# A change to a kernel

A Trainium2 kernel in raw Bass. Each change is traced through the code before it is run; then its result is given, and at the end why.

## The inputs

From the reference program:

~~~python
kernel_name = 'mk_seq_postln_d1_jaxref_r8_9eb48a'
~~~

The reference program's inputs, by name, type and shape:

~~~text
L0_attn_hidden_states: float32 [16, 256, 256]
L0_attn_qkv_w: float32 [6144, 256]
L0_attn_out_w: float32 [256, 2048]
L0_attn_gate_w: float32 [2048, 256]
L0_attn_norm_w: float32 [2048]
L0_ffn_gate_w: float32 [256, 64]
L0_ffn_bias: float32 [64]
L0_ffn_w_gate: float32 [64, 256, 96]
L0_ffn_w_up: float32 [64, 256, 96]
L0_ffn_w_down: float32 [64, 96, 256]
L0_ffn_ws_gate: float32 [256, 96]
L0_ffn_ws_up: float32 [256, 96]
L0_ffn_ws_down: float32 [96, 256]
~~~

## The kernel

This version passes the check below. Parts that the changes do not touch are left out, as marked.

~~~python
import concourse.bass as bass
from concourse import mybir
from contextlib import ExitStack
F32 = mybir.dt.float32
F16 = mybir.dt.float16
U32 = mybir.dt.uint32
ALU = mybir.AluOpType
ACT = mybir.ActivationFunctionType
P = 128
SEQS, T, HID = 16, 256, 256
TOK = SEQS * T
HEADS, HD = 32, 64
INNER = HEADS * HD
QH = 4
NQ = HEADS // QH
STEPS = SEQS * NQ
NT = T // P
NC = HID // P
QW, GW, OW = NC * 3 * 256, NC * 256, 2 * HID
PREP = QW + GW + OW
W_SCALE = 1024.0
EPS = 1e-5
EXP, TOPK, GROUPS, TOPG, FF = 64, 6, 8, 4, 96
CAP = 2 * ((2 * 128) * TOPK // EXP)
ROUTE_SCALE = 2.5
PAIRS = EXP // 2
ROW = HID + EXP
BANDS = 112
BAND = 64
NEG = -1e30
REGIONS = 4
# ... lines 32 to 35 left out
OUTBUF = 4
PAIR_W = 2 * 2 * NC * FF + 2 * HID
FIN = 2
FINALS = TOK // P // FIN
# ... lines 40 to 45 stand in the diff
EARLY = 3
def split_ranges(quad):
    n = PARTS if quad < EARLY else 2
    return [(i * (PARTS * PART // n), (i + 1) * (PARTS * PART // n)) for i in range(n)]
# ... lines 50 to 55 stand in the diff
def wait_apart(eng, passed, *waits):
    for sem, v in waits:
        wait(eng, sem, v)
    eng.sem_inc(passed, 1)
class Chain:
    def __init__(self, eng, sem, before, passed=None):
        self.eng, self.sem, self.before, self.n, self.passed = eng, sem, before, 0, passed
# ... lines 63 to 69 left out
def block_kernel(nc, x, xT, wprep, normw, decay, eye, tri, w_router, bias2, w_shared, w_shared_down,
                 w_experts, w_down, slot_consts, out):
    grows = nc.dram_tensor("gather_rows", (TOK, ROW), F32, kind="Internal").ap()
    sums = nc.dram_tensor("sums", (REGIONS * TOK + 3 * P, HID), F32, kind="Internal").ap()
    x1_split = nc.dram_tensor("x1_split", (SEQS, P, 2 * NC * T), F16, kind="Internal").ap()
    x_t = x.rearrange("(b t p) n -> b p t n", t=NT, p=P)
    xT_t = xT.rearrange("(c p) (b n) -> b p c n", p=P, b=SEQS)
    shared_t = sums[0:TOK, :].rearrange("(b t p) n -> b p t n", t=NT, p=P)
    x1_t = sums[TOK:2 * TOK, :].rearrange("(b t p) n -> b p t n", t=NT, p=P)
    rows_t = grows.rearrange("(b t p) n -> b p t n", t=NT, p=P)
    out_t = out.rearrange("(c p k) n -> c p k n", p=P, k=FIN)
    with ExitStack() as ctx:
        def sb(name, shape, dt=F32):
            return ctx.enter_context(nc.sbuf_tensor(f"sb_{name}", shape, dt))
        def sem(name):
            return ctx.enter_context(nc.semaphore(name))
        W = sb("W", [P, 2 * NQ * (QW + GW)], F16)
        Wv = W[:, :].rearrange("p (s q n) -> p s q n", s=2, q=NQ)
        Wo = sb("Wo", [P, 2, NQ, OW], F16)
        stage = sb("stage", [P, 2, PREP])
        D = sb("D", [P, NQ, QH * T])
# ... lines 91 to 94 left out
        xn = sb("xn", [P, NT, HID])
# ... lines 96 to 101 left out
        v32 = [sb(f"v32{i}", [P, NT, QH * HD]) for i in range(2)]
        gt = [sb(f"gt{i}", [P, 2 * T]) for i in range(2)]
        S = sb("S", [P, QH, T + P])
        y32 = sb("y32", [P, 2 * T])
        yh = sb("yh", [P, 2 * T], F16)
        yl = sb("yl", [P, 2 * T], F16)
        sq = sb("sq", [P, 2 * T])
# ... lines 109 to 114 left out
        st6 = sb("st6", [P, 2, FIN, 6])
        mv = sb("mv", [P, FIN, 2])
        vv = sb("vv", [P, FIN])
# ... lines 118 to 120 left out
        fmv = sb("fmv", [P, FACT, FIN, 2])
# ... lines 122 to 129 left out
        wsd = sb("wsd", [FF, HID])
# ... lines 131 to 140 left out
        g8 = sb("g8", [P, NT, 8])
# ... lines 142 to 157 left out
        ids = sb("ids", [EXP, BAND])
        idsg = sb("idsg", [EXP, BAND])
        idss = sb("idss", [EXP, BAND])
        first = sb("first", [EXP, 1])
        slotc = sb("slotc", [EXP, 3 + PAIRS + BAND])
        pick, pairof, region, dummy = (slotc[:, 0:2], slotc[:, 2:2 + PAIRS], slotc[:, 2 + PAIRS:3 + PAIRS],
                                       slotc[:, 3 + PAIRS:3 + PAIRS + BAND])
        bandg = sb("bandg", [EXP, BANDS])
        bands = sb("bands", [EXP, BANDS])
        gidx = sb("gidx", [BANDS, PAIRS], U32)
        sidx = sb("sidx", [BANDS, PAIRS], U32)
        zeros = sb("zeros", [P, HID])
        flat = stage[:, :, :].rearrange("p s n -> p (s n)")
        at = [0]
        def carve(parts, bufs, n):
            at.append(at[-1] + bufs * n)
            return flat[0:parts, at[-2]:at[-1]].rearrange("p (s n) -> p s n", s=bufs)
        xg = carve(BANDS, XRING, ROW)
        wo = carve(BANDS, OUTBUF, HID)
        xgT = carve(P, 2, NC * BANDS).rearrange("p s (c n) -> p s c n", c=NC)
        mhs, mh, mhT = carve(BANDS, 2, FF), carve(BANDS, 2, FF), carve(FF, 2, BANDS)
        W32 = W[:, :].bitcast(F32)
        D1 = D[:, :, :].rearrange("p q n -> p (q n)")
        Wo32 = Wo[:, :, :, :].rearrange("p w q n -> p (w q n)").bitcast(F32)
        in_w, in_d = 8, NQ * QH * T // PAIR_W
        ring = [W32[:, r * PAIR_W:(r + 1) * PAIR_W] for r in range(in_w)]
        ring += [D1[:, r * PAIR_W:(r + 1) * PAIR_W] for r in range(in_d)]
        ring += [Wo32[:, r * PAIR_W:(r + 1) * PAIR_W] for r in range(RING - in_w - in_d)]
        ring_gu = [s[:, 0:4 * NC * FF].rearrange("p (e c n) -> p e c n", e=2, c=NC) for s in ring]
        ring_d = [s[0:FF, 4 * NC * FF:PAIR_W].rearrange("p (e n) -> p e n", e=2) for s in ring]
        late = 2 * in_w * PAIR_W
        units = [xe[:, j, :] for j in range(UNIT_EARLY)]
        units += [W[:, late + j * 2 * NC * T:late + (j + 1) * 2 * NC * T] for j in range(SEQS - 1 - UNIT_EARLY)]
# ... lines 191 to 205 stand in the diff
        s_init = sem("s_init")
        s_tri = sem("s_tri")
        s_nwin, s_nw = sem("s_nwin"), sem("s_nw")
# ... lines 209 to 211 left out
        s_decay = [sem(f"s_decay{i}") for i in range(NQ)]
# ... lines 213 to 243 left out
        s_ugu, s_uact, s_ush = sem("s_ugu"), sem("s_uact"), sem("s_ush")
        s_udn, s_uev = sem("s_udn"), sem("s_uev")
        s_ust = [sem(f"s_ust{i}") for i in range(UEV)]
# ... lines 247 to 249 left out
        s_zero = sem("s_zero")
# ... lines 251 to 255 left out
        s_mgu, s_mhs, s_mh = sem("s_mgu"), sem("s_mhs"), sem("s_mh")
        s_mht, s_mhT = sem("s_mht"), sem("s_mhT")
        s_md, s_wo = sem("s_md"), sem("s_wo")
# ... lines 259 to 271 stand in the diff
            for q in range(NQ):
                step(0, q)
            with eng.Fori(1, SEQS) as b:
                for q in range(NQ):
                    step(b, q)
            for q in range(NQ):
                step(SEQS, q)
        def behind(b):
            return not (isinstance(b, int) and b == 0)
        @block.sync
        def _(sp):
            def load_weights(Q):
                if Q >= 2:
                    sp.wait_ge(s_wl, parts_split(Q - 2, PARTS))
                sp.dma_start(stage[:, Q % 2, :], wprep[Q]).then_inc(s_stage[Q % 2], 16)
            def load_decays(Q):
                sp.dma_start(D[:, Q, :], decay[Q]).then_inc(s_decay[Q], 16)
            sp.dma_start(xs[:, :].rearrange("p (c n) -> p c n", c=NC), xT_t[0]).then_inc(s_xin, 16)
            for i in range(PARTS):
                sp.dma_start(stage[:, 0, i * PART:(i + 1) * PART], wprep[0][:, i * PART:(i + 1) * PART]).then_inc(s_part[i], 16)
            sp.dma_start(nw[:, :], normw).then_inc(s_nwin, 16)
            sp.dma_start(stage[:, 0, PARTS * PART:PREP], wprep[0][:, PARTS * PART:PREP]).then_inc(s_stage[0], 16)
# ... lines 294 to 297 left out
            small = [(ident[:, :], eye), (triu32[:, :], tri), (wr[:, :, :], w_router), (b2[:, :, :], bias2),
                     (wsh[:, :, :], w_shared), (wsd[:, :], w_shared_down), (slotc[:, :], slot_consts)]
            sp.wait_ge(s_x, 1)
            sp.dma_start(xs[:, :].rearrange("p (c n) -> p c n", c=NC), xT_t[1]).then_inc(s_xin, 16)
            load_decays(2)
            for Q in range(3, NQ):
                load_weights(Q)
                load_decays(Q)
                if Q == NQ // 2:
                    for dst, src in small:
                        sp.dma_start(dst, src).then_inc(s_const, 16)
            sp.wait_ge(s_init, 1)
# ... lines 310 to 315 stand in the diff
            def load_tokens(b):
                sp.wait_ge(s_z, b)
                sp.dma_start(xn[:, :, :], x_t[bass.ds(b - 1, 1)].rearrange("o p t n -> (o p) t n")).then_inc(s_xn, 16)
            def store_x1(b):
                sp.wait_ge(s_x1, b)
                sp.dma_start(x1_t[bass.ds(b - 1, 1)].rearrange("o p t n -> (o p) t n"), xr[:, :, 0:HID]).then_inc(s_x1r, 16)
            def store_split(b):
                sp.wait_ge(s_x1l, b)
                sp.dma_start(x1_split[bass.ds(b - 1, 1)].rearrange("o p n -> (o p) n"),
                             x1hl[:, :, :, :].rearrange("p w c n -> p (w c n)")).then_inc(s_x1s, 16)
            def store_rows(b):
                sp.wait_ge(s_w, b)
                sp.dma_start(rows_t[bass.ds(b - 1, 1)].rearrange("o p t n -> (o p) t n"), xr[:, :, :]).then_inc(s_rows, 16)
            with sp.Fori(1, SEQS) as b:
                sp.wait_ge(s_x, b + 1)
                ahead = (b + 1) % SEQS
                sp.dma_start(xs[:, :].rearrange("p (c n) -> p c n", c=NC),
                             xT_t[bass.ds(ahead, 1)].rearrange("o p c n -> (o p) c n")).then_inc(s_xin, 16)
                load_tokens(b)
                store_x1(b)
                store_split(b)
                store_rows(b)
            load_tokens(SEQS)
            def load_unit(j):
                sp.dma_start(units[j].rearrange("p w c n -> p (w c n)"), x1_split[j]).then_inc(s_un[j >= UNIT_EARLY], 16)
            def load_pair(p, r):
                sp.dma_start(ring[r][:, 0:4 * NC * FF], w_experts[p]).then_inc(s_ring[r], 16)
                sp.dma_start(ring[r][0:FF, 4 * NC * FF:PAIR_W], w_down[p]).then_inc(s_ring[r], 16)
            sp.wait_ge(s_x1s, 16 * SEQS)
            for j in range(UNIT_EARLY):
                load_unit(j)
            sp.wait_ge(s_g, STEPS)
            for j in range(UNIT_EARLY, SEQS - 1):
# ... lines 349 to 370 stand in the diff
            def group(dst, terms, **kw):
                for i, (a, m) in enumerate(terms):
                    last = nc.tensor.matmul(dst, a, m, start=(i == 0), stop=(i == len(terms) - 1), **kw)
                return last
# ... lines 375 to 380 left out
            def transposed(b, q, bank, cols):
                for u in range(2):
                    last = group(bank[:, u * T:(u + 1) * T],
# ... lines 384 to 386 left out
            def weights_split(b, q, part):
                if isinstance(b, int) and b == 0:
                    pe.wait_ge(s_wl, parts_split(q, part))
            def project_q(b, q, g):
# ... lines 391 to 393 left out
                wait(pe, s_ve, g)
                transposed(b, q, pA, lambda c: c * 256).then_inc(s_q, 1)
            def project_k(b, q, g):
                weights_split(b, q, 1)
                wait(pe, s_ge, g)
                transposed(b, q, pB, lambda c: PART + c * 256).then_inc(s_k, 1)
            def project_v(b, q, g):
                weights_split(b, q, 2)
                pe.wait_ge(s_qe, g + 1)
                for t in range(NT):
                    last = group(pA[:, t * T:(t + 1) * T],
# ... lines 405 to 407 left out
            def project_gate(b, q, g):
                weights_split(b, q, 3)
                pe.wait_ge(s_ke, g + 1)
                transposed(b, q, pB, lambda c: 3 * PART + c * 256).then_inc(s_g, 1)
            def scores(q, h):
                pe.wait_ge(s_ql, h + 1)
                pe.wait_ge(s_kl, h + 1)
                wait(pe, s_Sm, 2 * h)
# ... lines 416 to 424 left out
            def attention(q, h):
                pe.wait_ge(s_Sm, 2 * h + 2)
                pe.wait_ge(s_ve, h + 1)
                wait(pe, s_sq, h)
# ... lines 429 to 438 left out
            def output(b, q, h):
# ... lines 440 to 442 left out
                for u in range(2):
                    for t in range(NT):
                        for n, (w, y) in enumerate(PASSES):
                            last = nc.tensor.matmul(
                                pO[:, t * HID:(t + 1) * HID], (yh, yl)[y][:, u * T + t * P:u * T + (t + 1) * P],
                                Wo[:, w, q, u * HID:(u + 1) * HID], start=(q == 0 and u == 0 and t == 0 and n == 0),
                                stop=(q == NQ - 1 and u == 1 and n == 2), skip_group_check=True)
                last.then_inc(s_D, 1)
            def piece(b, q, h):
                if q in (1, 2, 3, 5):
                    wait(pe, s_sq, h)
                if q == 1:
                    pe.wait_ge(s_acc, 8 * b)
                    for t in range(NT):
                        last = group(pC[:, t:t + 1], [(acc[:, t * P:(t + 1) * P], ones[:, 0:1])])
                    last.then_inc(s_ss, 1)
                if q == 2:
                    pe.wait_ge(s_x1, b)
                    for t in range(NT):
                        for c in range(NC):
                            last = nc.tensor.transpose(pC[:, c * T + t * P:c * T + (t + 1) * P],
                                                       xr[:, t, c * P:(c + 1) * P], ident[:, :])
                    last.then_inc(s_T, 1)
                if q == 3:
                    pe.wait_ge(s_x1T, b)
                    for t in range(NT):
                        last = group(pC[:, t * EXP:(t + 1) * EXP],
                                     [(x1T[:, c, t * P:(t + 1) * P], wr[:, c, :]) for c in range(NC)])
                    last.then_inc(s_r, 1)
                if q == 5:
                    pe.wait_ge(s_mask, b)
                    nc.tensor.matmul(pC[0:EXP, 0:T], mask[:, 0, :], triu[:, 0:T], start=True, stop=False)
                    nc.tensor.matmul(pC[0:EXP, P:T], mask[:, 1, :], triu[:, 0:P], start=False, stop=True).then_inc(s_cum, 1)
            def unit_gate_up(j):
                if j == 0:
                    pe.wait_ge(s_wshl, 1)
                    pe.wait_ge(s_ve, STEPS)
                if j == 1:
                    pe.wait_ge(s_Sm, 2 * STEPS - 1)
                if j < SEQS - 1:
# ... lines 483 to 499 stand in the diff
            def bank_of_attention(b, q):
                done = {2: s_sse, 3: s_x1T, 4: s_th, 6: s_cume}.get(q)
                if behind(b) and done is not None:
                    pe.wait_ge(done, b)
            def step(b, q):
                g = b * NQ + q
# ... lines 506 to 519 stand in the diff
                    project_k(b, q, g)
                if has(g - 1):
                    scores((q - 1) % NQ, g - 1)
                if has(g - 2):
                    bank_of_attention(b, q)
                    attention((q - 2) % NQ, g - 2)
                if tail:
                    for u in ("g0 g1", "d0 g2")[q].split():
                        unit(u)
                if has(g):
                    project_v(b, q, g)
                    project_gate(b, q, g)
                if has(g - 2):
                    output(b, (q - 2) % NQ, g - 2)
# ... lines 534 to 540 stand in the diff
                    pe.wait_ge(s_tri, 1)
            sequences(pe, step)
            pe.wait_ge(s_ids, 1)
# ... lines 544 to 551 stand in the diff
                wait(pe, s_xgT, p - 1)
                for c in range(NC):
                    last = nc.tensor.transpose(pT[p % 2][:, c * P:c * P + BANDS], xg[:, r, c * P:(c + 1) * P],
                                               ident[0:BANDS, 0:BANDS])
                last.then_inc(s_mT, 1)
            def gate_up(p):
# ... lines 558 to 560 left out
                wait(pe, s_mh, p - 1)
                for c in range(NC):
                    for e in range(2):
                        last = nc.tensor.matmul(pH[p % 2][BAND * e:BAND * e + CAP, 0:2 * FF], xgT[:, p % 2, c, BAND * e:BAND * e + CAP],
                                                ring_gu[r][:, e, c, :], start=(c == 0), stop=(c == NC - 1))
# ... lines 566 to 572 stand in the diff
                wait(pe, s_wo, p - 1)
                for e in range(2):
                    last = nc.tensor.matmul(pDn[p % 2][BAND * e:BAND * e + CAP, 0:HID], mhT[:, p % 2, BAND * e:BAND * e + CAP],
                                            ring_d[p % RING][:, e, :], start=True, stop=True)
                last.then_inc(s_md, 1)
            pe.wait_ge(s_ge, STEPS)
# ... lines 579 to 586 stand in the diff
                    transpose_tokens(p + 1)
                if p < PAIRS:
                    gate_up(p)
                if 1 <= p <= PAIRS:
# ... lines 591 to 596 stand in the diff
                i = Q % 2
                if Q > 0 and 0 in parts:
                    act.wait_ge(s_stage[i], 16 * (Q // 2 + 1))
                for n, (a, z_) in enumerate(split_ranges(Q)):
# ... lines 601 to 604 left out
                    nc.scalar.activation(Wv[:, 0, Q, a:z_], stage[:, i, a:z_], ACT.Copy, scale=W_SCALE).then_inc(s_wh, 1)
# ... lines 606 to 610 left out
                for u in range(2):
                    a = QW + GW + u * HID
                    last = nc.scalar.activation(Wo[:, 0, Q, u * HID:(u + 1) * HID], stage[:, i, a:a + HID],
                                                ACT.Copy, scale=nw[:, 2 * Q + u:2 * Q + u + 1])
                last.then_inc(s_wh, 1)
            def act_q(q, g):
                act.wait_ge(s_q, g + 1)
                wait(act, s_ql, g)
                wait(act, s_S, 2 * (g - 1))
                bank = pA[:, :].rearrange("p (u n) -> p u n", u=2)
                nc.scalar.activation(q32[:, :, :], bank, ACT.Silu, scale=1 / W_SCALE)
                nc.scalar.activation(qh[q % 2][:, :, :], bank, ACT.Silu, scale=1 / W_SCALE).then_inc(s_qe, 1)
            def act_k(q, g):
                act.wait_ge(s_k, g + 1)
                wait(act, s_kl, g)
                bank = pB[:, :].rearrange("p (u n) -> p u n", u=2)
                nc.scalar.activation(k32[:, :, :], bank, ACT.Silu, scale=1 / W_SCALE)
                nc.scalar.activation(kh[q % 2][:, :, :], bank, ACT.Silu, scale=1 / W_SCALE).then_inc(s_ke, 1)
            def act_v(q, g):
                act.wait_ge(s_v, g + 1)
                wait(act, s_C, g - 1)
                nc.scalar.activation(v32[q % 2][:, :, :].rearrange("p t n -> p (t n)"), pA[:, :], ACT.Silu,
                                     scale=1 / W_SCALE).then_inc(s_ve, 1)
            def act_gate(q, g):
                act.wait_ge(s_g, g + 1)
                wait(act, s_y, g - 1)
                nc.scalar.activation(gt[q % 2][:, :], pB[:, :], ACT.Tanh, scale=0.5 / W_SCALE).then_inc(s_ge, 1)
            def act_y(h):
                act.wait_ge(s_y, h + 1)
                wait(act, s_D, h)
                nc.scalar.activation(yh[:, :], y32[:, :], ACT.Copy).then_inc(s_yh, 1)
                wait(act, s_fold, h)
                nc.scalar.activation(sq[:, :], pC[:, :], ACT.Square).then_inc(s_sq, 1)
# ... lines 644 to 650 stand in the diff
                act.wait_ge(s_udn, j + 1)
                wait(act, s_ust[j % UEV], 16 * (j // UEV))
# ... lines 653 to 658 stand in the diff
                if q == 3:
                    act.wait_ge(s_T, b)
                    act.wait_ge(s_x1s, 16 * b)
                    nc.scalar.activation(x1T[:, :, :].rearrange("p c n -> p (c n)"), pC[:, :], ACT.Copy)
                    nc.scalar.activation(x1hl[:, 0, :, :].rearrange("p c n -> p (c n)"), pC[:, :], ACT.Copy).then_inc(s_x1T, 1)
                if q == 4:
                    act.wait_ge(s_r, b)
                    nc.scalar.activation(th[:, :, :].rearrange("p t n -> p (t n)"), pC[:, 0:NT * EXP], ACT.Tanh,
                                         scale=0.5).then_inc(s_th, 1)
            def step(b, q):
                g = b * NQ + q
                if behind(b):
                    piece(b, q)
                early = isinstance(b, int) and b == 0 and q + 1 < EARLY
                if isinstance(b, int) and b == 0 and EARLY <= q + 1 < NQ:
# ... lines 674 to 686 left out
                    if early:
                        split_weights(q + 1, (3, PARTS))
                    act_gate(q, g)
# ... lines 690 to 704 stand in the diff
                bank = pT[p % 2][:, :].rearrange("p (c n) -> p c n", c=4)
                nc.scalar.activation(xgT[:, p % 2, :, :], bank[:, 0:NC, 0:BANDS], ACT.Copy).then_inc(s_xgT, 1)
            def inner(p):
                act.wait_ge(s_mgu, p + 1)
                wait(act, s_mh, p - 1)
                nc.scalar.activation(mhs[:, p % 2, :], pH[p % 2][0:BANDS, 0:FF], ACT.Silu).then_inc(s_mhs, 1)
            def evacuate_inner(p):
                act.wait_ge(s_mht, p + 1)
                wait(act, s_md, p - 1)
                nc.scalar.activation(mhT[:, p % 2, :], pHT[p % 2][0:FF, 0:BANDS], ACT.Copy).then_inc(s_mhT, 1)
            evacuate(0)
            for p in range(PAIRS + 1):
                if p + 1 < PAIRS:
                    evacuate(p + 1)
                if p < PAIRS:
# ... lines 720 to 733 stand in the diff
                i = Q % 2
                for n, (a, z_) in enumerate(split_ranges(Q)):
                    if n not in parts:
# ... lines 737 to 743 left out
                for u in range(2):
                    a = QW + GW + u * HID
                    cols = slice(u * HID, (u + 1) * HID)
                    last = nc.vector.scalar_tensor_tensor(Wo[:, 1, Q, cols], stage[:, i, a:a + HID],
# ... lines 748 to 750 left out
            def gate(q, h):
                dve.wait_ge(s_C, h + 1)
                dve.wait_ge(s_ge, h + 1)
                nc.vector.scalar_tensor_tensor(y32[:, :], gt[q % 2][:, :], 1.0, pC[:, :], ALU.add, ALU.mult).then_inc(s_y, 1)
            def low_y(h):
                dve.wait_ge(s_yh, h + 1)
                nc.vector.tensor_tensor(yl[:, :], y32[:, :], yh[:, :], ALU.subtract).then_inc(s_yl, 1)
# ... lines 758 to 763 left out
            def decayed(b, q, h, u):
                dve.wait_ge(s_S, 2 * h + u + 1)
                if isinstance(b, int) and u == 0 and b == 0:
# ... lines 767 to 772 left out
            def norm_sums(b):
                f = (2 * W_SCALE) ** 2
                dve.wait_ge(s_ss, b)
                nc.vector.tensor_scalar(ssv[:, :], pC[:, 0:NT], f / INNER, f * EPS, ALU.mult, ALU.add).then_inc(s_sse, 1)
            def residual(b):
# ... lines 778 to 791 left out
                nc.vector.tensor_scalar(vv[:, 0:NT], mv[:, 0:NT, 1], EPS, None, ALU.add).then_inc(s_var, 1)
# ... lines 793 to 849 left out
            def unit_product(j):
                dve.wait_ge(s_uact, j + 1)
                nc.vector.tensor_tensor(us[0:FF, j % 2, :], us[0:FF, j % 2, :], uu[0:FF, j % 2, :], ALU.mult).then_inc(s_ush, 1)
# ... lines 853 to 855 left out
            def running_counts(b):
                dve.wait_ge(s_cum, b)
                nc.vector.tensor_scalar(cumb[:, 0:T], pC[0:EXP, 0:T], carry[:, 0:1], None, ALU.add).then_inc(s_cume, 1)
# ... lines 859 to 871 left out
            def step(b, q):
# ... lines 873 to 909 left out
                if has(g - 1):
                    decayed(b, (q - 1) % NQ, g - 1, 0)
                if has(g - 2):
                    low_y(g - 2)
                if has(g - 1):
                    decayed(b, (q - 1) % NQ, g - 1, 1)
                if early:
                    split_weights(q + 1, (3, PARTS))
                if isinstance(b, int) and b == 0 and q == NQ - 1:
# ... lines 919 to 922 left out
                if isinstance(b, int) and b == SEQS and q == 2:
                    nc.vector.memset(wo, 0.0)
            nc.vector.memset(zeros[:, :], 0.0).then_inc(s_init, 1)
# ... lines 926 to 937 left out
            nc.vector.scalar_tensor_tensor(idss[:, :], ids[:, :], region, dummy, ALU.add, ALU.min)
            chain.link(nc.vector.tensor_scalar(idsg[:, :], ids[:, :], float(TOK - 1), None, ALU.min))
            for dst, src in ((bandg, idsg), (bands, idss)):
                for e, (a, z_) in enumerate(((0, BAND), (BAND, BANDS))):
                    last = nc.vector.tensor_scalar(dst[:, a:z_], src[:, 0:z_ - a], pick[:, e:e + 1], None, ALU.mult)
            last.then_inc(s_ids, 1)
# ... lines 944 to 959 stand in the diff
                    wait(dve, s_mht, p - 1)
                    nc.vector.tensor_tensor(mh[:, p % 2, :], mhs[:, p % 2, :], pH[p % 2][0:BANDS, FF:2 * FF],
# ... lines 962 to 971 stand in the diff
                    if i >= FACT:
                        dve.wait_ge(s_fo, i + 1 - FACT)
# ... lines 974 to 997 stand in the diff
            def split_tokens(b):
                at = (b % 2) * (NC * T)
                waits = [(s_xin, 16 * (b + 1))]
                if not (isinstance(b, int) and b < 2):
                    waits.append((s_g, NQ * (b - 1)))
# ... lines 1003 to 1006 left out
            def add_squares(b, q, h):
                pool.wait_ge(s_sq, h + 1)
                wait(pool, s_acc, h)
                nc.gpsimd.tensor_tensor(fold[:, :], sq[:, 0:T], sq[:, T:2 * T], ALU.add).then_inc(s_fold, 1)
# ... lines 1011 to 1013 left out
                else:
                    pool.wait_ge(s_fold, h + 1)
                    nc.gpsimd.tensor_tensor(acc[:, :], acc[:, :], fold[:, :], ALU.add).then_inc(s_acc, 1)
            def unit_product(j):
                pool.wait_ge(s_uact, j + 1)
                nc.gpsimd.tensor_tensor(us[0:FF, j % 2, :], us[0:FF, j % 2, :], uu[0:FF, j % 2, :], ALU.mult).then_inc(s_ush, 1)
            def step(b, q):
                g = b * NQ + q
                last_b = isinstance(b, int) and b == SEQS
                if last_b and q == 2:
                    unit_product(2)
                if behind(b) and q == 2:
                    pool.wait_ge(s_sse, b)
                    nc.gpsimd.tensor_tensor(rstd1[:, :], ssv[:, :], mhalf[:, 0:NT], ALU.pow).then_inc(s_rstd1, 1)
                    if last_b:
                        unit_product(3)
                    pool.wait_ge(s_var, b)
                    nc.gpsimd.tensor_tensor(rstd2[:, 0:NT], vv[:, 0:NT], mhalf[:, 0:NT], ALU.pow).then_inc(s_rstd2, 1)
                if has(g - 2):
                    add_squares(b, (q - 2) % NQ, g - 2)
                if last_b and q == 0:
# ... lines 1035 to 1041 stand in the diff
            nc.gpsimd.memset(mhalf[:, :], -0.5).then_inc(s_mhalf, 1)
            nc.gpsimd.iota(vals[:, :], [[1, CAP]], base=1, channel_multiplier=0, allow_small_or_imprecise_dtypes=True).then_inc(s_mhalf, 1)
            sequences(pool, step)
            def gather(p):
                r = p % XRING
                wait(pool, s_wo, p + 1 - XRING)
                nc.gpsimd.indirect_dma_start(xg[:, r, :], None, grows[:, :],
# ... lines 1049 to 1075 stand in the diff
    import numpy as np
    import concourse.bacc as bacc
    from concourse.bass_utils import run_bass_kernel_spmd
    a = {k: np.asarray(v) for k, v in inputs.items()}
    x = np.ascontiguousarray(a["L0_attn_hidden_states"]).reshape(TOK, HID)
    qkv = a["L0_attn_qkv_w"].reshape(NQ, QH, 3, HD, NC, P).transpose(0, 5, 2, 4, 1, 3).reshape(NQ, P, QW)
    gate = a["L0_attn_gate_w"].reshape(NQ, QH * HD, NC, P).transpose(0, 3, 2, 1).reshape(NQ, P, GW)
    wout = a["L0_attn_out_w"].reshape(HID, NQ, 2, P).transpose(1, 3, 2, 0).reshape(NQ, P, OW)
    slope = ((1.0 / 2.0 ** (8.0 / HEADS)) ** (np.arange(HEADS, dtype=np.float32) + np.float32(1.0))).astype(np.float32)
    slope = (slope * np.float32(1.0 - 0 / (32 - 1 + 1e-05) + 1e-05)).astype(np.float32)
    dist = np.arange(T)[None, :] - np.arange(P)[:, None]
    decay = np.where(dist >= 0, np.exp(-slope.astype(np.float64)[:, None, None] * np.maximum(dist, 0)), 0.0).astype(np.float32)
# ... lines 1088 to 1096 stand in the diff
    arrays = {
        "x": x,
        "xT": x.T,
        "wprep": np.concatenate([qkv, gate, wout], axis=2),
        "normw": a["L0_attn_norm_w"].reshape(HEADS // 2, P).T,
        "decay": decay,
        "eye": np.eye(P, dtype=np.float32),
        "tri": tri,
        "w_router": by_chunk(a["L0_ffn_gate_w"]),
        "bias2": np.broadcast_to(a["L0_ffn_bias"][None, None, :], (P, NT, EXP)),
        "w_shared": by_chunk(np.concatenate([a["L0_ffn_ws_gate"], a["L0_ffn_ws_up"]], axis=1)),
        "w_shared_down": a["L0_ffn_ws_down"],
        "w_experts": gu.transpose(0, 4, 1, 3, 2, 5).reshape(PAIRS, P, 4 * NC * FF),
        "w_down": a["L0_ffn_w_down"].reshape(PAIRS, 2, FF, HID).transpose(0, 2, 1, 3).reshape(PAIRS, FF, 2 * HID),
        "slot_consts": slot_consts,
    }
    arrays = {k: np.ascontiguousarray(v) for k, v in arrays.items()}
    nc = bacc.Bacc("TRN2", target_bir_lowering=False, num_devices=1)
    aps = {k: nc.dram_tensor(k, v.shape, mybir.dt.from_np(v.dtype), kind="ExternalInput").ap() for k, v in arrays.items()}
    out = nc.dram_tensor("out", (TOK, HID), F32, kind="ExternalOutput").ap()
    block_kernel(nc, **aps, out=out)
    r = run_bass_kernel_spmd(nc, [arrays], core_ids=[0])
    return r.results[0]["out"].reshape(SEQS, T, HID)
~~~

## The check

Each version is built for the chip and then run in the instruction-level simulator with its race detector on. The run must end, and the outputs must be finite and agree with the reference within bounds. A version can fail by a data race, a semaphore race, a deadlock, NaN or inf, wrong values, a read of memory that it has not written, or a refusal by the build. The simulator fills memory that was never written with NaN and refuses most reads of bytes that still belong to an earlier tile. The race detector takes semaphore waits and drains, with what follows from them, as order. Queue order serves between TensorE's matmuls and transposes, except in the row-tile case below; on another engine it does not order a compute instruction's write after an earlier compute instruction's read, whatever the distance. It also counts as data races, when nothing orders them, two engines on one PSUM bank and 32-partition quadrant, reads included; two matmuls from different row tiles of one tiling mode into one bank and quadrant; and two Pool instructions in which different Q7 cores both read or both write the same 16 partitions, the cores being counted from each operand's start partition. A wait on an engine's compute instruction covers its earlier compute instructions. Most reads of SBUF or PSUM bytes last written under another tensor's name are refused, padding included.

## Change 1, to the kernel above

~~~diff
--- before.py
+++ after.py
@@ -40,6 +40,10 @@
 FACT = 4
 UNIT_EARLY = 4
 UEV = 4
+UNITS_AHEAD = 10
+SERIAL = 4
+LANE1 = (PAIRS - SERIAL) // 2
+ADDS = 4
 LN1_LINKS, ROUTE_LINKS, FIND_LINKS = 2, 14, 5
 PARTS = 4
 PART = NC * 256
@@ -50,6 +54,12 @@
 def parts_split(quad, part):
     before = sum(len(split_ranges(i)) + 1 for i in range(quad))
     return before + part * len(split_ranges(quad)) // PARTS + 1
+def lane(p):
+    return p % 2 if p < PAIRS - SERIAL else 0
+def turn(p):
+    return p // 2 if p < PAIRS - SERIAL else LANE1 + p - (PAIRS - SERIAL)
+def pool_adds(c):
+    return c % ADDS != ADDS - 1
 def wait(eng, sem, value):
     if not (isinstance(value, int) and value <= 0):
         eng.wait_ge(sem, value)
@@ -191,15 +201,18 @@
         units = [u.rearrange("p (w c n) -> p w c n", w=2, c=NC) for u in units] + [x1hl[:, :, :, :]]
         us, uu = q32, k32
         ue = [xh[:, :].bitcast(F32), xl[:, :].bitcast(F32), gt[0][:, :], gt[1][:, :]]
-        CHUNK = REGIONS * FIN * HID
-        fin = []
-        for area, words in ((W32, NQ * (QW + GW)), (D1, NQ * QH * T), (Wo32, NQ * OW), (flat, 2 * PREP)):
-            fin += [area[:, i * CHUNK:(i + 1) * CHUNK].rearrange("p (r k n) -> p r k n", r=REGIONS, k=FIN)
-                    for i in range(words // CHUNK)]
-        assert len(fin) >= FINALS
+        late_sh = [y32[:, :], sq[:, :]] + [a[:, :, :].rearrange("p t n -> p (t n)") for a in (v32[0], v32[1], z, xn)]
+        late_sh = [a.rearrange("p (k n) -> p k n", k=FIN) for a in late_sh]
+        CHUNK = 2 * FIN * HID
+        fin0 = []
+        for area, words in ((D1, NQ * QH * T), (Wo32, NQ * OW), (flat, 2 * PREP)):
+            fin0 += [area[:, i * CHUNK:(i + 1) * CHUNK].rearrange("p (r k n) -> p r k n", r=2, k=FIN)
+                     for i in range(words // CHUNK)]
+        fin1 = [W32[:, i * CHUNK:(i + 1) * CHUNK].rearrange("p (r k n) -> p r k n", r=2, k=FIN) for i in range(FINALS)]
+        assert len(fin0) >= FINALS
         pA, pB, pC, pO = [ctx.enter_context(nc.psum_tensor(n, [P, 512], F32)) for n in ("pA", "pB", "pC", "pO")]
         pS = ctx.enter_context(nc.psum_tensor("pS", [P, QH, 512], F32))
-        pT, pH, pHT, pDn = [pA, pS[:, 0, :]], [pB, pS[:, 1, :]], [pC, pO], [pS[:, 2, :], pS[:, 3, :]]
+        pT, pH, pHT, pDn = [pA, pS[:, 0, :]], [pB, pS[:, 1, :]], [pC, pC], [pS[:, 2, :], pS[:, 3, :]]
         pGU, pUD = [pA, pS[:, 0, :]], [pS[:, 2, :], pS[:, 3, :]]
         s_dve_passed, s_pool_passed = sem("s_dve_passed"), sem("s_pool_passed")
         s_const = sem("s_const")
@@ -259,13 +272,15 @@
         s_sc = [sem(f"s_sc{i}") for i in range(2)]
         s_fl = [sem(f"s_fl{i}") for i in range(FINALS)]
         s_fp = sem("s_fp")
+        s_fb = [sem(f"s_fb{i}") for i in range(FINALS // 4)]
+        s_fr = sem("s_fr")
         s_fadd, s_fst, s_fag = sem("s_fadd"), sem("s_fst"), sem("s_fag")
         s_fv, s_frs, s_nm, s_fo, s_out = sem("s_fv"), sem("s_frs"), sem("s_nm"), sem("s_fo"), sem("s_out")
         block = ctx.enter_context(nc.Block())
         HALF = [(0, 64), (64, 128)]
-        TAIL = ["g0 g1", "d0 g2 d1 g3 d2 g4 d3", "", "d4", "g5 g6 d5 g7 d6 d7", "", "g8 g9 d8 g10 d9 g11 d10", "",
-                "d11 g12 g13 d12 d13 g14 g15 d14 d15"]
-        BY_POOL = 12
+        TAIL = ["g0 g1", "d0 g2 d1 g3 d2 g4", "", "d3 d4", "g5 g6 d5 d6", "", "g7 g8 d7 g9 d8 d9"]
+        UP_AT = {1 + 4 * i: UNITS_AHEAD + i for i in range(SEQS - UNITS_AHEAD)}
+        DOWN_AT = {p + 2: j for p, j in UP_AT.items()}
         def has(g):
             return not isinstance(g, int) or 0 <= g < STEPS
         def sequences(eng, step):
@@ -310,6 +325,8 @@
             for i in range(2, REGIONS):
                 sp.dma_start(sums[TOK * i:TOK * (i + 1), :].rearrange("(p k) n -> p (k n)", p=P).rearrange("p (r m) -> p r m", m=HID),
                              zeros[:, :].unsqueeze(1).broadcast_to([P, TOK // P, HID])).then_inc(s_zero, 16)
+            sp.dma_start(sums[UNITS_AHEAD * T:TOK, :].rearrange("(p r) m -> p r m", p=P),
+                         zeros[:, :].unsqueeze(1).broadcast_to([P, (TOK - UNITS_AHEAD * T) // P, HID])).then_inc(s_zero, 16)
             for i, done in enumerate((s_rows, s_x1r, s_x1s)):
                 at = REGIONS * TOK + i * P
                 sp.dma_start(sums[at:at + P, :], zeros[:, :]).then_inc(done, 16)
@@ -349,22 +366,24 @@
                 load_unit(j)
             for r in range(in_w):
                 load_pair(r, r)
+            store_x1(SEQS)
+            store_rows(SEQS)
             sp.wait_ge(s_Sm, 2 * STEPS)
             for r in range(in_w, in_w + in_d):
                 load_pair(r, r)
             sp.wait_ge(s_D, STEPS)
             for r in range(in_w + in_d, RING):
                 load_pair(r, r)
-            store_x1(SEQS)
-            store_rows(SEQS)
             for p in range(RING, PAIRS):
                 sp.wait_ge(s_md, p - RING + 1)
                 load_pair(p, p % RING)
-            regions = sums[0:REGIONS * TOK, :].rearrange("(r c p k) n -> c p r k n", r=REGIONS, p=P, k=FIN)
-            for lane in range(2):
-                sp.wait_ge(s_sc[lane], 16 * (PAIRS // 2))
+            lanes = sums[0:REGIONS * TOK, :].rearrange("(s r c p k) n -> s c p r k n", s=2, r=2, p=P, k=FIN)
+            sp.wait_ge(s_sc[1], 16 * LANE1)
             for c in range(FINALS):
-                sp.dma_start(fin[c], regions[c]).then_inc(s_fl[c], 16)
+                sp.dma_start(fin1[c], lanes[1][c]).then_inc(s_fb[c // 4], 16)
+            sp.wait_ge(s_sc[0], 16 * (PAIRS - LANE1))
+            for c in range(FINALS):
+                sp.dma_start(fin0[c], lanes[0][c]).then_inc(s_fl[c], 16)
             sp.wait_ge(s_out, 16 * FINALS)
         @block.tensor
         def _(pe):
@@ -483,17 +502,26 @@
                     pe.wait_ge(s_un[j >= UNIT_EARLY], 16 * (UNIT_EARLY if j < UNIT_EARLY else SEQS - 1 - UNIT_EARLY))
                 else:
                     pe.wait_ge(s_x1l, SEQS)
-                wait(pe, s_uact, j - 1)
+                if j < UNITS_AHEAD:
+                    wait(pe, s_uact, j - 1)
+                    bank = pGU[j % 2]
+                else:
+                    pe.wait_ge(s_uev, j)
+                    bank = pO
                 for s in range(2):
-                    last = group(pGU[j % 2][0:FF, s * T:(s + 1) * T],
+                    last = group(bank[0:FF, s * T:(s + 1) * T],
                                  [((wshh, wshl)[w][:, c, s * FF:(s + 1) * FF], units[j][:, t, c, :])
                                   for c in range(NC) for w, t in PASSES])
                 last.then_inc(s_ugu, 1)
             def unit_down(j):
                 pe.wait_ge(s_ush, j + 1)
-                wait(pe, s_uev, j - 1)
+                if j < UNITS_AHEAD:
+                    wait(pe, s_uev, j - 1)
                 for t in range(NT):
-                    last = group(pUD[j % 2][:, t * HID:(t + 1) * HID], [(us[0:FF, j % 2, t * P:(t + 1) * P], wsd[:, :])])
+                    if j < UNITS_AHEAD:
+                        last = group(pUD[j % 2][:, t * HID:(t + 1) * HID], [(us[0:FF, j % 2, t * P:(t + 1) * P], wsd[:, :])])
+                    else:
+                        last = group(pO[:, t * HID:(t + 1) * HID], [(us[0:FF, j % 2, t:T:FIN], wsd[:, :])])
                 last.then_inc(s_udn, 1)
             def unit(u):
                 (unit_gate_up if u[0] == "g" else unit_down)(int(u[1:]))
@@ -506,14 +534,8 @@
                 tail = isinstance(b, int) and b == SEQS
                 if tail and q >= 2:
                     piece(b, q, STEPS)
-                    if q == 2:
-                        unit_down(4)
-                    if q == 3:
-                        for u in "g5 g6 d5 g7 d6 d7".split():
-                            unit(u)
-                    if q == 5:
-                        for u in "g8 g9 d8 g10 d9 g11 d10".split():
-                            unit(u)
+                    for u in {2: "d3 d4", 3: "g5 g6 d5 d6", 5: "g7 g8 d7 g9 d8 d9"}.get(q, "").split():
+                        unit(u)
                     return
                 if has(g):
                     project_q(b, q, g)
@@ -534,7 +556,7 @@
                 if behind(b):
                     piece(b, q, g - 1)
                 if tail and q == 1:
-                    for u in "d1 g3 d2 g4 d3".split():
+                    for u in "d1 g3 d2 g4".split():
                         unit(u)
                 if isinstance(b, int) and b == 0 and q == NQ - 1:
                     pe.wait_ge(s_const, 16 * 7)
@@ -544,8 +566,6 @@
             for dst, a in ((pC, bandg), (pO, bands)):
                 last = nc.tensor.matmul(dst[0:BANDS, 0:PAIRS], a[:, :], pairof, start=True, stop=True)
             last.then_inc(s_idp, 1)
-            for u in "d11 g12 g13 d12 d13 g14 g15 d14 d15".split():
-                unit(u)
             def transpose_tokens(p):
                 r = p % XRING
                 pe.wait_ge(s_gath[r], 16 * (p // XRING + 1))
@@ -566,7 +586,7 @@
                 last.then_inc(s_mgu, 1)
             def transpose_inner(p):
                 pe.wait_ge(s_mh, p + 1)
-                wait(pe, s_mhT, p - 1)
+                wait(pe, s_mhT, p)
                 nc.tensor.transpose(pHT[p % 2][0:FF, 0:BANDS], mh[:, p % 2, :], ident[0:BANDS, 0:BANDS]).then_inc(s_mht, 1)
             def down(p):
                 pe.wait_ge(s_mhT, p + 1)
@@ -579,8 +599,8 @@
             pe.wait_ge(s_Sm, 2 * STEPS)
             for bank in pH:
                 nc.tensor.matmul(bank[0:BANDS, 0:2 * FF], zeros[:, 0:BANDS], zeros[:, 0:2 * FF], start=True, stop=True)
-            pe.wait_ge(s_uact, SEQS)
-            pe.wait_ge(s_uev, SEQS)
+            pe.wait_ge(s_uact, UNITS_AHEAD)
+            pe.wait_ge(s_uev, UNITS_AHEAD)
             transpose_tokens(0)
             for p in range(PAIRS + 2):
                 if p + 1 < PAIRS:
@@ -591,6 +611,10 @@
                     transpose_inner(p - 1)
                 if p >= 2:
                     down(p - 2)
+                if p in UP_AT:
+                    unit_gate_up(UP_AT[p])
+                if p in DOWN_AT:
+                    unit_down(DOWN_AT[p])
         @block.scalar
         def _(act):
             def split_weights(Q, parts=range(PARTS + 1)):
@@ -644,7 +668,7 @@
             def unit_inner(j):
                 act.wait_ge(s_ugu, j + 1)
                 wait(act, s_udn, j - 1)
-                bank = pGU[j % 2]
+                bank = pGU[j % 2] if j < UNITS_AHEAD else pO
                 nc.scalar.activation(us[0:FF, j % 2, :], bank[0:FF, 0:T], ACT.Silu, scale=1 / W_SCALE)
                 nc.scalar.activation(uu[0:FF, j % 2, :], bank[0:FF, T:2 * T], ACT.Copy, scale=1 / W_SCALE).then_inc(s_uact, 1)
             def unit_store(j):
@@ -653,6 +677,10 @@
                 nc.scalar.activation(ue[j % UEV], pUD[j % 2][:, :], ACT.Copy).then_inc(s_uev, 1)
                 act.wait_ge(s_uev, j + 1)
                 act.dma_start(shared_t[j], ue[j % UEV].rearrange("p (t n) -> p t n", t=NT)).then_inc(s_ust[j % UEV], 16)
+            def unit_keep(j):
+                act.wait_ge(s_udn, j + 1)
+                nc.scalar.activation(late_sh[j - UNITS_AHEAD], pO[:, :].rearrange("p (k n) -> p k n", k=FIN),
+                                     ACT.Copy).then_inc(s_uev, 1)
             def unit(u):
                 (unit_inner if u[0] == "g" else unit_store)(int(u[1:]))
             def piece(b, q):
@@ -690,15 +718,13 @@
                 if isinstance(b, int) and b == 0 and q == NQ - 1:
                     act.wait_ge(s_const, 16 * 7)
                     nc.scalar.activation(wshh[:, :, :], wsh[:, :, :], ACT.Copy, scale=W_SCALE).then_inc(s_wshh, 1)
-                if isinstance(b, int) and b == SEQS:
+                if isinstance(b, int) and b == SEQS and q < len(TAIL):
                     for u in TAIL[q].split():
                         unit(u)
             act.wait_ge(s_xin, 16)
             nc.scalar.activation(xh[:, 0:NC * T], xs[:, :], ACT.Copy).then_inc(s_xh, 1)
             split_weights(0)
             sequences(act, step)
-            for u in TAIL[NQ].split():
-                unit(u)
             def evacuate(p):
                 act.wait_ge(s_mT, p + 1)
                 wait(act, s_mgu, p - 1)
@@ -720,14 +746,18 @@
                     inner(p)
                 if p >= 1:
                     evacuate_inner(p - 1)
+                if p in UP_AT:
+                    unit_inner(UP_AT[p])
+                if p in DOWN_AT:
+                    unit_keep(DOWN_AT[p])
             for c in range(FINALS):
                 act.wait_ge(s_nm, c + 1)
                 for k in range(FIN):
-                    last = nc.scalar.activation(fin[c][:, 1, k, :], fin[c][:, 0, k, :], ACT.Identity,
+                    last = nc.scalar.activation(fin1[c][:, 1, k, :], fin1[c][:, 0, k, :], ACT.Identity,
                                                 scale=frs[:, c % FACT, k:k + 1], bias=nmr[:, c % FACT, k:k + 1])
                 last.then_inc(s_fo, 1)
                 act.wait_ge(s_fo, c + 1)
-                act.dma_start(out_t[c], fin[c][:, 1, :, :]).then_inc(s_out, 16)
+                act.dma_start(out_t[c], fin1[c][:, 1, :, :]).then_inc(s_out, 16)
         @block.vector
         def _(dve):
             def split_weights(Q, parts=range(PARTS + 1)):
@@ -944,16 +974,24 @@
             dve.wait_ge(s_idp, 1)
             nc.vector.tensor_copy(gidx[:, :], pC[0:BANDS, 0:PAIRS])
             nc.vector.tensor_copy(sidx[:, :], pO[0:BANDS, 0:PAIRS]).then_inc(s_idx, 1)
-            for j in range(BY_POOL, SEQS):
-                unit_product(j)
             def weigh(p):
                 dve.wait_ge(s_md, p + 1)
-                wait(dve, s_sc[p % 2], 16 * (p // 2 + 1 - OUTBUF // 2))
+                if p >= OUTBUF:
+                    dve.wait_ge(s_sc[lane(p - OUTBUF)], 16 * (turn(p - OUTBUF) + 1))
                 for e in range(2):
                     a = BAND * e
                     last = nc.vector.tensor_scalar(wo[a:a + CAP, p % OUTBUF, :], pDn[p % 2][a:a + CAP, 0:HID],
                                                    xg[a:a + CAP, p % XRING, HID + 2 * p + e:HID + 2 * p + e + 1], None, ALU.mult)
                 last.then_inc(s_wo, 1)
+            def first_sums(i):
+                dve.wait_ge(s_fb[i], 64)
+                if i == 0:
+                    dve.wait_ge(s_uev, SEQS)
+                for c in range(4 * i, 4 * i + 4):
+                    nc.vector.tensor_tensor(fin1[c][:, 0, :, :], fin1[c][:, 0, :, :], fin1[c][:, 1, :, :], ALU.add).then_inc(s_fr, 1)
+                for c in range(max(4 * i, UNITS_AHEAD), 4 * i + 4):
+                    dve.wait_ge(s_fr, 4 * i + 4 + max(0, 4 * i - UNITS_AHEAD))
+                    nc.vector.tensor_tensor(fin1[c][:, 0, :, :], fin1[c][:, 0, :, :], late_sh[c - UNITS_AHEAD], ALU.add).then_inc(s_fr, 1)
             for p in range(PAIRS + 2):
                 if p < PAIRS:
                     dve.wait_ge(s_mhs, p + 1)
@@ -962,10 +1000,20 @@
                                             ALU.mult).then_inc(s_mh, 1)
                 if p >= 2:
                     weigh(p - 2)
+                if p in UP_AT:
+                    unit_product(UP_AT[p])
+                if p >= PAIRS - 1:
+                    first_sums(p - (PAIRS - 1))
+            first_sums(FINALS // 4 - 1)
             for c in range(FINALS + 2):
                 if c < FINALS:
-                    dve.wait_ge(s_fl[c], 16)
-                    nc.vector.tensor_tensor(fin[c][:, 0, :, :], fin[c][:, 0, :, :], fin[c][:, 1, :, :], ALU.add).then_inc(s_fadd, 1)
+                    if pool_adds(c):
+                        dve.wait_ge(s_fp, sum(map(pool_adds, range(c + 1))))
+                    else:
+                        dve.wait_ge(s_fl[c], 16)
+                        nc.vector.tensor_tensor(fin0[c][:, 0, :, :], fin0[c][:, 0, :, :], fin0[c][:, 1, :, :], ALU.add).then_inc(s_fr, 1)
+                        dve.wait_ge(s_fr, FINALS + SEQS - UNITS_AHEAD + c // ADDS + 1)
+                    nc.vector.tensor_tensor(fin1[c][:, 0, :, :], fin1[c][:, 0, :, :], fin0[c][:, 0, :, :], ALU.add).then_inc(s_fadd, 1)
                 if 1 <= c <= FINALS:
                     i = c - 1
                     dve.wait_ge(s_fst, c)
@@ -974,24 +1022,18 @@
                     for k in range(FIN):
                         last = nc.vector.bn_aggr(fmv[:, i % FACT, k, :], st6[:, i % 2, k, :])
                     last.then_inc(s_fag, 1)
-                if c < FINALS:
-                    dve.wait_ge(s_fadd, 2 * c + 1)
-                    dve.wait_ge(s_fp, c + 1)
-                    nc.vector.tensor_tensor(fin[c][:, 0, :, :], fin[c][:, 0, :, :], fin[c][:, 2, :, :], ALU.add).then_inc(s_fadd, 1)
-                if 1 <= c <= FINALS:
-                    dve.wait_ge(s_fag, c)
-                    if c >= 2:
-                        dve.wait_ge(s_frs, c - 1)
-                    nc.vector.tensor_scalar(vv[:, :], fmv[:, (c - 1) % FACT, :, 1], EPS, None, ALU.add).then_inc(s_fv, 1)
                 if c >= 2:
                     i = (c - 2) % FACT
                     dve.wait_ge(s_frs, c - 1)
                     nc.vector.scalar_tensor_tensor(nmr[:, i, :], fmv[:, i, :, 0], -1.0, frs[:, i, :],
                                                    ALU.mult, ALU.mult).then_inc(s_nm, 1)
+                if 1 <= c <= FINALS:
+                    dve.wait_ge(s_fag, c)
+                    nc.vector.tensor_scalar(vv[:, :], fmv[:, (c - 1) % FACT, :, 1], EPS, None, ALU.add).then_inc(s_fv, 1)
                 if c < FINALS:
-                    dve.wait_ge(s_fadd, 2 * c + 2)
+                    dve.wait_ge(s_fadd, c + 1)
                     for k in range(FIN):
-                        last = nc.vector.bn_stats(st6[:, c % 2, k, :], fin[c][:, 0, k, :])
+                        last = nc.vector.bn_stats(st6[:, c % 2, k, :], fin1[c][:, 0, k, :])
                     last.then_inc(s_fst, 1)
         @block.gpsimd
         def _(pool):
@@ -1035,7 +1077,7 @@
                     unit_product(0)
                     unit_product(1)
                 if last_b and q == 2:
-                    for j in range(4, BY_POOL):
+                    for j in range(4, UNITS_AHEAD):
                         unit_product(j)
                 if q == 3 and not last_b:
                     split_tokens(b + 1)
@@ -1049,27 +1091,27 @@
                                              bass.IndirectOffsetOnAxis(ap=gidx[:, p:p + 1], axis=0)).then_inc(s_gath[r], 16)
             def scatter(p):
                 pool.wait_ge(s_wo, p + 1)
-                wait(pool, s_sc[p % 2], 16 * (p // 2))
+                wait(pool, s_sc[lane(p)], 16 * turn(p))
                 nc.gpsimd.indirect_dma_start(sums[:, :], bass.IndirectOffsetOnAxis(ap=sidx[:, p:p + 1], axis=0),
-                                             wo[:, p % OUTBUF, :], None, compute_op=ALU.add).then_inc(s_sc[p % 2], 16)
+                                             wo[:, p % OUTBUF, :], None, compute_op=ALU.add).then_inc(s_sc[lane(p)], 16)
             pool.wait_ge(s_idx, 1)
             pool.wait_ge(s_rows, 16 * (SEQS + 1))
             for p in range(AHEAD):
                 gather(p)
-            pool.wait_ge(s_zero, 16 * (REGIONS - 2))
+            pool.wait_ge(s_zero, 16 * (REGIONS - 1))
             pool.wait_ge(s_x1r, 16 * (SEQS + 1))
-            for done in s_ust:
-                pool.wait_ge(done, 16 * SEQS // UEV)
+            for i, done in enumerate(s_ust):
+                pool.wait_ge(done, 16 * len(range(i, UNITS_AHEAD, UEV)))
             for p in range(PAIRS):
                 if p + AHEAD < PAIRS:
                     gather(p + AHEAD)
                 scatter(p)
-            for c in range(FINALS + 1):
-                if c < FINALS:
+            for c in range(FINALS + 2):
+                if c < FINALS and pool_adds(c):
                     pool.wait_ge(s_fl[c], 16)
-                    nc.gpsimd.tensor_tensor(fin[c][:, 2, :, :], fin[c][:, 2, :, :], fin[c][:, 3, :, :], ALU.add).then_inc(s_fp, 1)
-                if c >= 1:
-                    i = c - 1
+                    nc.gpsimd.tensor_tensor(fin0[c][:, 0, :, :], fin0[c][:, 0, :, :], fin0[c][:, 1, :, :], ALU.add).then_inc(s_fp, 1)
+                if c >= 2:
+                    i = c - 2
                     pool.wait_ge(s_fv, i + 1)
                     nc.gpsimd.tensor_tensor(frs[:, i % FACT, :], vv[:, :], mhalf[:, :], ALU.pow).then_inc(s_frs, 1)
 def kernel(**inputs):
@@ -1088,9 +1130,10 @@
     decay = decay.reshape(NQ, QH, P, T).transpose(0, 2, 1, 3).reshape(NQ, P, QH * T)
     tri = np.concatenate([np.triu(np.ones((P, P), np.float32)), np.ones((P, T - P), np.float32)], axis=1)
     e = np.arange(EXP)
+    lanes = np.array([lane(p) for p in range(PAIRS)])[e // 2]
     slot_consts = np.concatenate([e[:, None] % 2 == np.arange(2)[None, :], e[:, None] // 2 == np.arange(PAIRS)[None, :],
-                                  TOK * (e[:, None] % REGIONS),
-                                  REGIONS * TOK + BAND * (e[:, None] % REGIONS) + np.arange(BAND)[None, :]],
+                                  TOK * (2 * lanes + e % 2)[:, None],
+                                  REGIONS * TOK + BAND * (2 * lanes + e % 2)[:, None] + np.arange(BAND)[None, :]],
                                  axis=1).astype(np.float32)
     by_chunk = lambda w: w.reshape(NC, P, -1).transpose(1, 0, 2)
     gu = np.stack([a["L0_ffn_w_gate"], a["L0_ffn_w_up"]], axis=1).reshape(PAIRS, 2, 2, NC, P, FF)
~~~

### Trace

1. Diff in order.
- Constants and helpers: UNITS_AHEAD, SERIAL, LANE1, ADDS, lane, turn, pool_adds.
- Buffers: late_sh on y32, sq, v32, z, xn; fin split into fin0 (D, Wo, stage) and fin1 (W); pHT becomes pC twice; new s_fb, s_fr.
- Schedule: TAIL shortened, UP_AT/DOWN_AT added.
- SP: zeros over late shared rows, earlier store_x1/store_rows, lane-wise final loads.
- PE: units 10..15 on pO inside the expert loop, strided lhsT, stricter s_mhT wait.
- ACT: unit_keep, final output into fin1.
- DVE: new weigh wait, first_sums, reordered final loop.
- Pool: scatter lanes, lower s_ust waits, final loop.
- Host: slot_consts.

2. Lanes. PAIRS=32 and LANE1=14. Lane 0 holds p=0,2..26 (turns 0..13), then 28..31 (turns 14..17), 18 scatters. Lane 1 holds 1,3..27, 14 scatters. SP waits `16 * LANE1`=224 and `16 * (PAIRS - LANE1)`=288, both exact. scatter(28) waits s_sc[0] at 224, which is scatter(26). One scatter per lane is in flight, so weigh's `16 * (turn(p - OUTBUF) + 1)` names one increment: p=4 waits s_sc[0] 16, p=31 waits s_sc[1] 224. wo slot p%4 is thereby free.

3. Addresses. Region is `2*lane + e%2`: lane 0 uses 0,1 and lane 1 uses 2,3. Dummy rows run to 16384+192+63=16639, below 16768. SP's `s=2, r=2` view has region 2s+r, which agrees. Can a fin1 load meet a lane 0 scatter? Only regions 2,3 are read while lane 0 touches 0,1 and its own dummy rows. The old code already had two unordered accumulating lanes over `sums[:, :]`, so disjoint rows separate these as well. The Trainium skill's DMA page says an accumulate beside another access of the same bytes loses data; the same bytes do not occur here.

4. Zeros. Rows 2560..4095 give 128x12 rows; shared_t[j] now covers j<10, rows 0..2559. s_zero gets 3x16 and Pool waits 48. s_ust: range(i,10,4) has 3,3,2,2 entries, matching the stores per slot.

5. Tail in the sequences. PE order is g0 g1; d0 g2; d1 g3 d2 g4; d3 d4; g5 g6 d5 d6; g7 g8 d7 g9 d8 d9. ACT's order is the same, split by q. d3 needs s_ush 4, Pool's unit_product(3) after s_sse; piece 1 gives s_ss before that. d6 waits s_uev 5. ACT's g9 waits s_udn 8, which is d7, issued by PE before g9. No cycle. SP's early store_rows(16) waits s_w 16; nothing before s_w needs the later ring loads.

6. Units in the expert loop. UP_AT is {1:10, 5:11, 9:12, 13:13, 17:14, 21:15}; DOWN_AT is p+2. At p=1 PE waits s_uev 10 and writes pO. Is DVE's sidx read of pO finished? transpose_tokens waits on a gather, and gathers wait s_idx, which closes it. ACT's unit_inner(10) waits s_ugu 11 and s_udn 9; DVE multiplies at p=1 (s_ush 11); PE's down at p=3 overwrites pO after s_ush, hence after ACT's read; ACT's keep gives s_uev 11; g11 at p=5 waits 11. The last, g15 at p=21, waits s_uev 15, and keep(15) comes at p=23. us slot 0 for unit 10 was last read by d8; s_udn 9 covers it. s_ush moves from Pool (ten) to DVE with a dependency between.

7. pHT on pC only. PE's transpose_inner(p) waits `s_mhT, p`, so ACT's copy of p-1 is done. ACT does that copy in its iteration p, after mht p and s_md p-2; PE reaches transpose_inner(p) in its iteration p+1. No loop forms. gidx's read of pC precedes through s_idx.

8. Late order of tokens. `us[0:FF, j % 2, t:T:FIN]` has 128 columns, tokens 2p+t; pO half t becomes k=t of late_sh. Chunk c with P=128, k=2 is exactly sequence c, token 256c+2p+k. Values agree. late_sh areas belong to finished sequence work: y32 (yl reads), sq (Pool's fold), v32 (PE), z and xn (DVE). ACT reaches keep(10) behind gathers issued by Pool after s_idx, so the DVE, PE and Pool users precede. The shape of z is left out.

9. fin1 against W. W is 16384 words and fin1 takes 16x1024, all of it. PAIR_W=1280, so ring slots 0..7 end at 10240 and the units end at 15872. D holds 6 ring slots and Wo room for 3. RING is left out; at 17, pairs 17..24 are the last in W, at 16 pairs 16..23. SP's s_sc[1]=224 implies s_md 28, past those and past g15, which PE issued at p=21. Only a RING below 16 would put pairs 30 or 31 in W; no printed line shows that. fin0: 8+4+5=17 chunks, enough for 16, loaded after s_sc[0]=288, which implies the last weigh.

10. first_sums. DVE at p=31 waits s_fb[0] 64, which needs scatter(27) and so weigh(27) of iteration 29: already issued. All sixteen s_fb increments are grouped four to a semaphore and awaited in full. s_uev 16 is reached at ACT p=23. s_fr: i=2 waits 12, leaves 14; i=3 adds 4, waits 18, leaves 22. In the final loop c=3 waits 23.

11. Same-engine reads on DVE: the Vector page warns that the DRAIN does not protect a read after write. fin1[0..2] first sums are covered by the s_fr 18 wait. Late adds of c=12..15 (counts 19..22) are read at c=12, after the wait for 23. c=10,11 are covered by 18. This ordering holds.

12. Final loop. Pool adds c=0,1,2,4..; s_fp targets 1,2,3,4 fit. c=1: s_fst 1, aggr, s_fag 1, vv. c=2: wait s_frs 1, nmr, then vv is overwritten after Pool's read. Pool's pow(i) comes in its iteration i+2, after add i+2; DVE needs that add first, so no cycle. At c=17 DVE waits s_frs 16, Pool's pow(15) at 17, with s_fv 16 from DVE's c=16. st6 slot c%2 was read by aggr(c-2), awaited through s_fag c-1. nmr and frs reuse is held by s_fo in aggr. ACT writes fin1[:,1] after s_nm, which follows all DVE reads of it.

13. Weighing. No fault follows from the printed lines. The riskiest new access is fin1's overwrite of W while pairs 28..31 still run; `sp.wait_ge(s_sc[1], 16 * LANE1)` closes it with the ring slots then in D and Wo. The residual doubt lies in RING and the detector's view of reads of sums beside lane 0 scatters. The forecast is a pass.

Verdict before the run: it passes the check (chance of passing: 82 in 100).

### Result

The version passed the check. It also gave the right result on a Trainium2 chip.

## Why change 1 passed

A near version failed with a data race:

~~~text
PsumBankConflict: PSUM bank conflict (core 0): PE WRITE(pC) and the earlier Activation READ(pC) both use PSUM bank 2, partitions 0-31, and nothing orders them: the earlier instruction is Activation instruction #1158 and engine PE is only synchronized with Activation instructions through #1157.
Prior Instruction I-3494 : ACT Activation wait:S[s_mht]>=1 out=[dt.float32@sb_stage_set+4416:[[5120, 96], [1, 112]]] in=[dt.float32@pC_set:[[512, 96], [1, 112]], 0, 1, 0] func=ActivationFunctionType.Copy  update:S[s_mhT]++1
[cut]
~~~

From that version to this one:

~~~diff
--- before.py
+++ after.py
@@ -213,5 +213,5 @@
         pA, pB, pC, pO = [ctx.enter_context(nc.psum_tensor(n, [P, 512], F32)) for n in ("pA", "pB", "pC", "pO")]
         pS = ctx.enter_context(nc.psum_tensor("pS", [P, QH, 512], F32))
-        pT, pH, pHT, pDn = [pA, pS[:, 0, :]], [pB, pS[:, 1, :]], [pC[:, 0:256], pC[:, 256:512]], [pS[:, 2, :], pS[:, 3, :]]
+        pT, pH, pHT, pDn = [pA, pS[:, 0, :]], [pB, pS[:, 1, :]], [pC, pC], [pS[:, 2, :], pS[:, 3, :]]
         pGU, pUD = [pA, pS[:, 0, :]], [pS[:, 2, :], pS[:, 3, :]]
         s_dve_passed, s_pool_passed = sem("s_dve_passed"), sem("s_pool_passed")
@@ -587,5 +587,5 @@
             def transpose_inner(p):
                 pe.wait_ge(s_mh, p + 1)
-                wait(pe, s_mhT, p - 1)
+                wait(pe, s_mhT, p)
                 nc.tensor.transpose(pHT[p % 2][0:FF, 0:BANDS], mh[:, p % 2, :], ident[0:BANDS, 0:BANDS]).then_inc(s_mht, 1)
             def down(p):
~~~

The easiest place to break is the transpose output. The change gives `pO` to the late units (`bank = pO`), so `pHT` becomes `[pC, pC]` and consecutive pairs now share one PSUM bank. ACT reads that bank in `evacuate_inner`. `wait(pe, s_mhT, p)` keeps the transpose of pair p behind ACT's copy of pair p-1. The old bound `p - 1` was enough only while the pairs alternated between `pC` and `pO`.

The near version kept the `p - 1` bound and split `pC` into two column halves. For p=1 that bound is 0, so no wait is issued. The message names PE WRITE(pC) against Activation READ(pC) on bank 2, partitions 0-31. The prior instruction I-3494 waits `S[s_mht]>=1` and updates `s_mhT`, so it is ACT's copy for pair 0. The PE write is likely `transpose_inner(1)`. PE was synchronized only through #1157, and the read is #1158.

Disjoint columns do not help. The message and the Trainium skill's PSUM page both apply the rule per bank and 32-partition quadrant, reads included. With the stricter bound no cycle forms: ACT's copy of pair p-1 itself waits for `s_mht` p and `s_md` p-2, and these, like the counts that the waits ahead of it on ACT need, are available before `transpose_inner(p)`.

The trace in hindsight. The forecast was right. Step 7 decided it: it named the shared `pC` and the `s_mhT` bound of p. Step 13 ranked the overwrite of W by `fin1` as riskier; the near run shows that the bank sharing was where a version broke.

One detail in step 12 is false: "Pool's pow(i) comes in its iteration i+2, after add i+2". `pool_adds` is false for c=3, 7, 11 and 15, and c=16 and 17 have no add, so i=1, 5, 9, 13, 14 and 15 have none. The conclusion of no cycle stands.

Step 9 rested on the left-out `RING`, and step 8 on the left-out shape of `z`. The pass settles both for the simulator, as well as the doubt about reads of `sums` beside lane 0 scatters. The chip run gave right results.

To carry over. When a double-buffered PSUM output is moved onto one bank, check that the writer waits for the other engine's read of the immediately preceding item. Separate columns in the same bank and quadrant do not replace that wait.
